# Loading the first token blocks of the first FFN during the constants phase, at a fixed SBUF address shared with the FFN's hidden region

A Trainium2 kernel in raw Bass, reviewed for correctness before it was run.

## The reference

~~~python
import numpy as np
import jax
import jax.numpy as jnp
def _softmax(x, axis=-1):
    return jax.nn.softmax(x, axis=axis)
def _gelu(x):
    return jax.nn.gelu(x, approximate=True)
def _silu(x):
    return jax.nn.silu(x)
def _sigmoid(x):
    return jax.nn.sigmoid(x)
def _layernorm(x, axis=-1, eps=1e-05):
    m = jnp.mean(x, axis=axis, keepdims=True)
    v = jnp.var(x, axis=axis, keepdims=True)
    return (x - m) / jnp.sqrt(v + eps)
def _scatter_add(tgt, idx, src, axis=0):
    return tgt.at[idx].add(src)
def _segment_sum(src, seg, n):
    return jax.ops.segment_sum(src, seg, n)
kernel_name = 'mk_macaron_d1_jaxref_r4_24a286'
def setup_inputs(seed: int=0):
    np.random.seed(seed)
    _w = jnp.asarray
    def _L0_attn_setup():
        import jax, jax.numpy as jnp
        import numpy as np
        import math
        B, T, D, H = (4, 512, 256, 16)
        HD = D // H
        ROPE_BASE = 10000.0
        def apply_rope(x):
            t, hd = (x.shape[2], x.shape[3])
            half = hd // 2
            theta = 1.0 / ROPE_BASE ** (jnp.arange(0, hd, 2, dtype=jnp.float32) / hd)
            pos = jnp.arange(1, t + 1, dtype=jnp.float32)
            ang = pos[:, None] * theta[None, :]
            ang = jnp.concatenate([ang, ang], axis=-1)
            sin, cos = (jnp.sin(ang), jnp.cos(ang))
            rot = jnp.concatenate([-x[..., half:], x[..., :half]], axis=-1)
            return x * cos[None, None, :, :] + rot * sin[None, None, :, :]
        key = jax.random.key(seed)
        ks = jax.random.split(key, 9)
        s = 1.0 / math.sqrt(D)
        return {'x': jax.random.normal(ks[0], (B, T, D), dtype=jnp.float32), 'Wq': jax.random.normal(ks[1], (D, D), dtype=jnp.float32) * s, 'bq': jax.random.normal(ks[2], (D,), dtype=jnp.float32) * 0.01, 'Wk': jax.random.normal(ks[3], (D, D), dtype=jnp.float32) * s, 'bk': jax.random.normal(ks[4], (D,), dtype=jnp.float32) * 0.01, 'Wv': jax.random.normal(ks[5], (D, D), dtype=jnp.float32) * s, 'bv': jax.random.normal(ks[6], (D,), dtype=jnp.float32) * 0.01, 'Wo': jax.random.normal(ks[7], (D, D), dtype=jnp.float32) * s, 'bo': jax.random.normal(ks[8], (D,), dtype=jnp.float32) * 0.01}
    _L0_attn_in = _L0_attn_setup()
    def _L0_ffn_setup():
        import jax, jax.numpy as jnp
        import numpy as np
        B, S, D = (4, 1024, 256)
        E, F_EXP = (16, 512)
        F_C = 2.0
        F_SH = 512
        key = jax.random.key(seed)
        ks = jax.random.split(key, 8)
        s = 0.02
        return {'hidden_states': jax.random.normal(ks[0], (B, S, D), jnp.float32), 'gate_w': jax.random.normal(ks[1], (E, D), jnp.float32) * s, 'Wg': jax.random.normal(ks[2], (E, F_EXP, D), jnp.float32) * s, 'Wu': jax.random.normal(ks[3], (E, F_EXP, D), jnp.float32) * s, 'Wd': jax.random.normal(ks[4], (E, D, F_EXP), jnp.float32) * s, 'Ws_g': jax.random.normal(ks[5], (F_SH, D), jnp.float32) * s, 'Ws_u': jax.random.normal(ks[6], (F_SH, D), jnp.float32) * s, 'Ws_d': jax.random.normal(ks[7], (D, F_SH), jnp.float32) * s}
    _L0_ffn_in = _L0_ffn_setup()
    _d = {'L0_attn_x': _L0_attn_in['x'], 'L0_attn_Wq': _L0_attn_in['Wq'], 'L0_attn_bq': _L0_attn_in['bq'], 'L0_attn_Wk': _L0_attn_in['Wk'], 'L0_attn_bk': _L0_attn_in['bk'], 'L0_attn_Wv': _L0_attn_in['Wv'], 'L0_attn_bv': _L0_attn_in['bv'], 'L0_attn_Wo': _L0_attn_in['Wo'], 'L0_attn_bo': _L0_attn_in['bo'], 'L0_ffn_gate_w': _L0_ffn_in['gate_w'], 'L0_ffn_Wg': _L0_ffn_in['Wg'], 'L0_ffn_Wu': _L0_ffn_in['Wu'], 'L0_ffn_Wd': _L0_ffn_in['Wd'], 'L0_ffn_Ws_g': _L0_ffn_in['Ws_g'], 'L0_ffn_Ws_u': _L0_ffn_in['Ws_u'], 'L0_ffn_Ws_d': _L0_ffn_in['Ws_d']}
    _x0 = _d['L0_attn_x']
    _d['L0_attn_x'] = jax.random.normal(jax.random.fold_in(jax.random.key(seed), 1), (2, 2048, 256), dtype=_x0.dtype)
    del _x0
    return _d
def reference(L0_attn_x, L0_attn_Wq, L0_attn_bq, L0_attn_Wk, L0_attn_bk, L0_attn_Wv, L0_attn_bv, L0_attn_Wo, L0_attn_bo, L0_ffn_gate_w, L0_ffn_Wg, L0_ffn_Wu, L0_ffn_Wd, L0_ffn_Ws_g, L0_ffn_Ws_u, L0_ffn_Ws_d):
    def _L0_attn_ref(x, Wq, bq, Wk, bk, Wv, bv, Wo, bo):
        import jax, jax.numpy as jnp
        import numpy as np
        import math
        B, T, D, H = (4, 512, 256, 16)
        HD = D // H
        ROPE_BASE = 10000.0
        def apply_rope(x):
            t, hd = (x.shape[2], x.shape[3])
            half = hd // 2
            theta = 1.0 / ROPE_BASE ** (jnp.arange(0, hd, 2, dtype=jnp.float32) / hd)
            pos = jnp.arange(1, t + 1, dtype=jnp.float32)
            ang = pos[:, None] * theta[None, :]
            ang = jnp.concatenate([ang, ang], axis=-1)
            sin, cos = (jnp.sin(ang), jnp.cos(ang))
            rot = jnp.concatenate([-x[..., half:], x[..., :half]], axis=-1)
            return x * cos[None, None, :, :] + rot * sin[None, None, :, :]
        b, t, d = x.shape
        h, hd = (H, HD)
        q = x @ Wq.T + bq
        k = x @ Wk.T + bk
        v = x @ Wv.T + bv
        split = lambda z: z.reshape(b, t, h, hd).transpose(0, 2, 1, 3)
        q, k, v = (split(q), split(k), split(v))
        q = apply_rope(q)
        k = apply_rope(k)
        scale = math.sqrt(hd)
        att = jnp.einsum('bhqd,bhkd->bhqk', q, k) / scale
        mask = jnp.tril(jnp.ones((t, t), dtype=bool))
        att = jnp.where(mask[None, None, :, :], att, -jnp.inf)
        att = jax.nn.softmax(att, axis=-1)
        y = jnp.einsum('bhqk,bhkd->bhqd', att, v)
        y = y.transpose(0, 2, 1, 3).reshape(b, t, d)
        y = y @ Wo.T + bo
        return y
    def _L0_ffn_ref(hidden_states, gate_w, Wg, Wu, Wd, Ws_g, Ws_u, Ws_d):
        import jax, jax.numpy as jnp
        import numpy as np
        B, S, D = (4, 1024, 256)
        E, F_EXP = (16, 512)
        F_C = 2.0
        F_SH = 512
        b, s, d = hidden_states.shape
        e = gate_w.shape[0]
        cap = int(s * F_C / e)
        logits = jnp.einsum('bsd,ed->bse', hidden_states, gate_w)
        scores = jax.nn.softmax(logits, axis=-1).transpose(0, 2, 1)
        topk_w, topk_idx = jax.lax.top_k(scores, cap)
        x_tok = jnp.take_along_axis(hidden_states[:, None, :, :], topk_idx[..., None], axis=2)
        g = jnp.einsum('becd,efd->becf', x_tok, Wg)
        u = jnp.einsum('becd,efd->becf', x_tok, Wu)
        h = jax.nn.gelu(g, approximate=False) * u
        eo = jnp.einsum('becf,edf->becd', h, Wd) * topk_w[..., None]
        offs = (jnp.arange(b) * s)[:, None, None]
        flat_idx = (topk_idx + offs).reshape(-1)
        flat = jnp.zeros((b * s, d), hidden_states.dtype)
        flat = flat.at[flat_idx].add(eo.reshape(-1, d))
        out = flat.reshape(b, s, d)
        gs = jnp.einsum('bsd,fd->bsf', hidden_states, Ws_g)
        us = jnp.einsum('bsd,fd->bsf', hidden_states, Ws_u)
        shared = jnp.einsum('bsf,df->bsd', jax.nn.gelu(gs, approximate=False) * us, Ws_d)
        return out + shared
    x = L0_attn_x
    x = x + 0.5 * _L0_ffn_ref(_layernorm(x, axis=-1), L0_ffn_gate_w, L0_ffn_Wg, L0_ffn_Wu, L0_ffn_Wd, L0_ffn_Ws_g, L0_ffn_Ws_u, L0_ffn_Ws_d)
    x = x + _L0_attn_ref(_layernorm(x, axis=-1), L0_attn_Wq, L0_attn_bq, L0_attn_Wk, L0_attn_bk, L0_attn_Wv, L0_attn_bv, L0_attn_Wo, L0_attn_bo)
    x = x + 0.5 * _L0_ffn_ref(_layernorm(x, axis=-1), L0_ffn_gate_w, L0_ffn_Wg, L0_ffn_Wu, L0_ffn_Wd, L0_ffn_Ws_g, L0_ffn_Ws_u, L0_ffn_Ws_d)
    return x
_drawn_inputs = setup_inputs
def setup_inputs(seed=0):
    import zlib
    import numpy as np
    out = dict(_drawn_inputs(seed))
    spreads = {}
    factors = {'L0_attn_bq': 58.644,
     'L0_attn_bk': 64.0,
     'L0_attn_bv': 5.7,
     'L0_attn_bo': 16.242,
     'L0_ffn_gate_w': 8.0,
     'L0_ffn_Wg': 8.0,
     'L0_ffn_Wu': 8.0,
     'L0_ffn_Wd': 8.0,
     'L0_ffn_Ws_g': 4.386,
     'L0_ffn_Ws_u': 5.078,
     'L0_ffn_Ws_d': 4.747}
    for name, (base, spread) in spreads.items():
        noise = np.random.default_rng([zlib.crc32(name.encode()), seed]).standard_normal(out[name].shape)
        drawn = base * np.exp(spread * noise) if base else spread * noise
        out[name] = jnp.asarray(drawn.astype(out[name].dtype))
    for name, factor in factors.items():
        out[name] = (out[name] * factor).astype(out[name].dtype)
    return out
~~~

## The kernel before

This version passed the check below.

Parts that the change does not touch are left out, as marked.

~~~python
from contextlib import ExitStack
import numpy as np
B, S, D = 2, 2048, 256
N = B * S
P = 128
NT = N // P
TPB = S // P
NQ = NT // 4
E, F = 16, 512
CAP = S * 2 // E
H, HD = 16, 16
VW = HD + 1
DC = D // P
FC = F // P
ROW = D + E
WQ = 16
EPS = 1e-5
SAFE_NORMS = 14000.0
NBITS = 30
class Signal:
    def __init__(self, sem, by):
        self.sem, self.by, self.base, self.total = sem, by, 0, 0
    def part(self, ins, amount):
        ins.then_inc(self.sem, amount)
        self.total += amount
    def done(self, ins):
        self.part(ins, self.by)
    def bump(self, eng):
        eng.sem_inc(self.sem, self.by)
        self.total += self.by
    def at(self, n):
        return self.sem, self.base + n * self.by
    def wait(self, eng, n):
        if n > 0:
            eng.wait_ge(*self.at(n))
class Steps:
    def __init__(self, sem, names):
        self.sem, self.names, self.K = sem, names, len(names)
        self.at = {n: k for k, n in enumerate(names)}
        assert len(self.at) == self.K
        self.next = 0
    def value(self, name, i, d=0):
        c = self.at[name] + 1 + d * self.K
        return i * self.K + c
    def wait(self, eng, name, i, d=0):
        v = self.value(name, i, d)
        if isinstance(v, int) and v <= 0:
            return
        eng.wait_ge(self.sem, v)
    def done(self, ins, name):
        assert self.names[self.next] == name, (self.names[self.next], name)
        self.next = (self.next + 1) % self.K
        ins.then_inc(self.sem, 1)
    def skip(self, eng, i, names):
        first = self.at[names[0]]
        v = i * self.K + first
        if v > 0:
            eng.wait_ge(self.sem, v)
        for n in names:
            assert self.names[self.next] == n, (self.names[self.next], n)
            self.next = (self.next + 1) % self.K
        eng.sem_inc(self.sem, len(names))
# ... lines 63 to 69 left out
class Program:
    def __init__(self, nc, ins, out):
        import concourse.bass as bass
        from concourse import mybir
        self.nc, self.bass, self.ins, self.out = nc, bass, ins, out
        self.f32, self.f32r = mybir.dt.float32, mybir.dt.float32r
        self.bf16, self.i32 = mybir.dt.bfloat16, mybir.dt.int32
        self.ACT, self.ALU, self.AX = mybir.ActivationFunctionType, mybir.AluOpType, mybir.AxisListType
        def dram(name, shape):
            return nc.dram_tensor(name, shape, self.f32, kind="Internal").ap()
        self.x1 = dram("x_after_ffn1", [N, D])
        self.x2 = dram("x_after_attn", [N, D])
        self.table = dram("token_table", [N, ROW])
        self.qk = [dram(n, [B * H * 2 * HD, S]) for n in ("q_rows", "k_rows")]
        self.shift = dram("shift", [B * H, 2, S])
    def counter(self, name, by=1):
        if name not in self.signals:
            self.signals[name] = Signal(self.own.sem(name), by)
        return self.signals[name]
    def region(self, st, name, size):
        at = self.nc.sbuf_base + -self.nc.sbuf_base % 32
        st.sb(name, [P, size // 4])
        assert self.nc.sbuf_base == at + size
        return lambda n_, shape, dt, off=0: self.nc.alloc_sbuf_tensor_at(
            f"{name}_{n_}_{self.nc.next_id()}", shape, dt, offset=at + off)
    def settle(self, eng):
        eng.sem_inc(self.settled, 1)
    def scope(self):
        st = ExitStack()
        nc = self.nc
        tag = f"{nc.next_id()}_"
        st.sb = lambda name, shape, dt=self.f32: st.enter_context(nc.sbuf_tensor(tag + name, shape, dt))
        st.ps = lambda name, shape, dt=self.f32: st.enter_context(nc.psum_tensor(tag + name, shape, dt))
        st.sem = lambda name: st.enter_context(nc.semaphore(tag + name))
        st.steps = lambda name, names: Steps(st.sem(name), names)
        return st
    def load_stack(self, eng, dst, a, head, sem):
        tab, ds = self.qk[a], self.bass.ds
        for lo, n in ((0, 2 * HD), (2 * HD, HD)) if a == 0 else ((0, HD), (HD, 2 * HD)):
            eng.dma_start(dst[lo:lo + n, :].bitcast(self.f32), tab[ds(head * (2 * HD), n), :]).then_inc(sem, 16)
    def product3(self, pe, out, w_hi, w_lo, x_hi, x_lo, start, stop):
        pe.matmul(out, w_hi, x_hi, start=start, stop=False)
        pe.matmul(out, w_hi, x_lo, start=False, stop=False)
        return pe.matmul(out, w_lo, x_hi, start=False, stop=stop)
    def load_constants(self, st):
        nc, ALU = self.nc, self.ALU
        self.ident = st.sb("ident", [P, P])
        self.tri = st.sb("tri", [P, P], self.bf16)
        self.ones = st.sb("ones", [P, P], self.bf16)
        self.ones32 = st.sb("ones32", [P, P])
        G = P // WQ
        route = st.sb("route", [P, P + G + 8 + 1 + B * E + P])
        self.spread = route[:, 0:P]
        self.own_expert = route[:, P:P + G]
        self.own_column = route[:, P + G:P + G + 8]
        self.place = route[:, P + G + 8:P + G + 9]
        self.pick = route[:, P + G + 9:P + G + 9 + B * E]
        self.same_expert = route[:, P + G + 9 + B * E:]
        self.bits = st.sb("bits", [P, NBITS], self.i32)
        self.powers = st.sb("powers", [P, NBITS])
        self.gate = st.sb("gate", [P, DC, 7 * 2 * E], self.f32r)
        self.eps = st.sb("eps", [P, 1])
        self.settled = st.sem("settled")
        with self.scope() as t, nc.Block() as blk:
            raw, gate = t.sb("raw", [P, 2 * P]), t.sb("gate_raw", [P, DC, E])
            s_in, s_id, s_gate, s_cast = t.sem("in"), t.sem("ident"), t.sem("gate_in"), t.sem("cast")
            @blk.sync
            def _(sp):
                sp.dma_start(self.ident[:, :], self.ins["c_ident"]).then_inc(s_id, 16)
                sp.dma_start(raw[:, :], self.ins["c_masks"]).then_inc(s_in, 16)
                sp.dma_start(self.bits[:, :], self.ins["c_bits"]).then_inc(s_in, 16)
                sp.dma_start(gate[:, :, :], self.ins["gate_wT"].rearrange("(c p) e -> p c e", p=P)).then_inc(s_gate, 16)
                sp.dma_start(route[:, :], self.ins["c_route"]).then_inc(s_id, 16)
                sp.wait_ge(s_id, 32)
            @blk.vector
            def _(dve):
                dve.memset(self.ones32[:, :], 1.0)
                dve.memset(self.eps[:, :], EPS)
                dve.memset(self.gate[:, :, :].bitcast(self.f32), 0.0).then_inc(s_cast, 1)
                dve.wait_ge(s_in, 32)
                for k, m in enumerate((self.tri, self.ones)):
                    dve.tensor_copy(m[:, :], raw[:, k * P:(k + 1) * P])
                dve.tensor_copy(self.powers[:, :], self.bits[:, :])
                dve.wait_ge(s_gate, 16)
                dve.wait_ge(s_cast, 1)
                at = 3 * 2 * E
                dve.tensor_copy(self.gate[:, :, at:at + E], gate[:, :, :]).then_inc(s_cast, 1)
                dve.wait_ge(s_cast, 2)
                dve.tensor_tensor(self.gate[:, :, at + E:at + 2 * E], gate[:, :, :], self.gate[:, :, at:at + E].bitcast(self.f32),
                                  ALU.subtract).then_inc(s_cast, 1)
                dve.wait_ge(s_cast, 3)
    def ffn(self, x, out):
        nc, ALU, ACT, AX, bass = self.nc, self.ALU, self.ACT, self.AX, self.bass
        f32, f32r, bf16 = self.f32, self.f32r, self.bf16
        J, NI, W = NQ, NQ + E, 4 * P
        KN = 6
        with self.scope() as t, nc.Block() as blk:
            KB = 1024
            region = lambda name, size: self.region(t, name, size)
            columns_at = [region(f"columns{h}", 32 * KB) for h in range(2)]
            weights_at = [region(f"weights{k}", 24 * KB) for k in range(2)]
            hidden_at = region("hidden", 32 * KB)
            XT = [columns_at[h]("XT", [P, J, DC, W], f32r) for h in range(2)]
            wts = [weights_at[k]("wts", [P, 6, DC * F], f32r) for k in range(2)]
            xn_all = weights_at[0]("xn", [P, KN, 4, D], f32)
            hT = [hidden_at(f"hT{h}", [P, 2, FC, W], f32r, 16 * KB * h) for h in range(2)]
            xq_all = hidden_at("xq", [P, J, 4, D], f32)
            raw = [t.sb("raw_g", [P, DC, F]), t.sb("raw_u", [P, DC, F]), t.sb("raw_d", [P, FC, D])]
            gl, hf = t.sb("gl", [P, 2, W]), t.sb("hf", [P, 2, W])
            eo = t.sb("eo", [P, 2, 4, D])
            xr = t.sb("xr", [P, 2, 4, ROW])
            wt = t.sb("wt", [P, 2, 4])
            scores = t.sb("scores", [P, 4, B, 4, E])
            rows = t.sb("rows", [P, 4, P])
            idx = t.sb("idx", [P, E, B, CAP // P], self.i32)
            st6, mv = t.sb("st6", [P, 2, 4, 6]), t.sb("mv", [P, 2, 4, 2])
            std, rstd, shift = (t.sb(n_, [P, 2, 4]) for n_ in ("std", "rstd", "shift"))
            mx = t.sb("mx", [P, NT])
            cand, either, drop = (t.sb(n_, [P, 1], self.i32) for n_ in ("cand", "either", "drop"))
            ge, cnt = t.sb("ge", [P, 4 * P], bf16), t.sb("cnt", [P, 1])
            pGU = t.ps("pGU", [P, 4, W])
            pD = t.ps("pD", [P, 2, 2, D])
            pX, pC = t.ps("pX", [P, W]), t.ps("pC", [P, W])
            spare = xr[:, :, :, :].rearrange("p k q w -> p k (q w)")
            lg, dif, ex = (spare[:, k, o:o + NT * E].rearrange("p (t e) -> p t e", e=E)
                           for k, o in ((0, 0), (0, NT * E), (1, 0)))
            lgT = spare[:, 1, NT * E:NT * E + W]
            pL = lambda b: pD[:, b, :, :].rearrange("p r d -> p (r d)")
            by_tile = lambda b: (pX, pC)[b][:, :].rearrange("p (t h e) -> p t e h", h=2, e=E)
            pT = lambda q, c: pGU[:, 2 * (q % 2) + c, :]
            pG, pU = (lambda b: pGU[:, b, :]), (lambda b: pGU[:, 2 + b, :])
            turned = lambda c: (pX, pC)[c][:, :]
            xq = lambda q: xq_all[:, q, :, :]
            xn = lambda q: xn_all[:, q % KN, :, :]
            def weight(k, w, h):
                return wts[k][:, 2 * w + h, :].rearrange("p (c f) -> p c f", c=FC if w == 2 else DC)
            slot = lambda s: 1 if s < J else s % 2
            column = lambda s: s if s < J else s % 2
            sig = self.counter
            s_x = [sig(f"x{q}", 16) for q in range(J)]
            s_raw = [sig(f"raw{w}", 16) for w in range(3)]
            s_stored = [sig(f"stored{k}", 16) for k in range(KN)]
            s_scores = sig("scores_stored", 16 * 4 * B)
            s_res = [sig(f"res{k}", 16) for k in range(2)]
            s_so = [sig(f"shared_out{k}", 16) for k in range(2)]
            s_rows = [sig(f"gathered{k}", 64) for k in range(2)]
            s_sc = [sig(f"scattered{k}", 64) for k in range(2)]
            s_lg, s_lgT = sig("pe_lg"), sig("act_lgT")
            s_LT, s_L, s_turned, s_T, s_G, s_U, s_D, s_tot, s_rpe = (sig("pe_" + n_) for n_ in
                ("LT", "L", "rows", "T", "G", "U", "D", "tot", "route"))
            s_std, s_xn, s_xh, s_ex, s_gelu, s_hh, s_wh, s_tok = (sig("act_" + n_) for n_ in
                ("std", "xn", "xh", "ex", "gelu", "hh", "wh", "tok"))
            s_st6, s_mv, s_rstd, s_shift, s_xl, s_soft, s_rowed, s_mul, s_hl, s_ev, s_wl, s_wt, s_dif, s_cnt, s_v, s_go, s_hot, s_idx = (
                sig("dve_" + n_) for n_ in ("stats", "mv", "rstd", "shift", "xl", "soft", "rows", "mul", "hl", "ev", "wl", "wt",
                                            "dif", "cnt", "route", "go", "hot", "idx"))
            s_wls = sig("pool_wl")
            hooks = [(1, h) for h in "cfg"] + [(s, h) for s in range(2, J + 1) for h in "abcdefg"]
            search = {at: n for n, at in enumerate(hooks[:NBITS])}
            TE = TPB * E
            G = P // WQ
            NG = E // G
            FAR, ROUND = 4096.0, float(3 << 22)
            diag = t.sb("diag", [P, B * E])
            thr, need = t.sb("thr", [P, B, E]), t.sb("need", [P, B, E])
            gt, eq, sel = (t.sb(n_, [P, B, TPB, E], bf16) for n_ in ("gt", "eq", "sel"))
            hi, lo = t.sb("hi", [P, B * TE], bf16), t.sb("lo", [P, B * TE], bf16)
            own = t.sb("own", [P, B, NG, WQ, G])
            found = t.sb("found", [P, B, NG, 2, G])
            best = t.sb("best", [P, 1], self.i32)
            rank, quot = spare[:, 0, 0:B * TE], spare[:, 0, B * TE:2 * B * TE]
# ... lines 240 to 351 left out
                s_rpe.done(m)
            def spread_rows(t_):
                t_.wait_ge(*s_go.at(7))
                s_rpe.done(t_.matmul(pC[:, :], self.spread, own[:, :, :, :, :].rearrange("p b n w g -> p (b n w g)"),
                                     start=True, stop=True))
            R = J - 2
            route_dve = {(R - 1, "g"): [thresholds], (R, "a"): [masks], (R, "b"): [needed], (R, "d"): [select], (R, "e"): [slots],
                         (R, "f"): [digits], (R, "g"): [lambda v: low_digit(v, 0)],
                         (R + 1, "a"): [lambda v: high_digit(v, 0)],
                         (R + 1, "f"): [lambda v: columns_of(v, 0), lambda v: low_digit(v, 1)],
                         (R + 1, "g"): [lambda v: high_digit(v, 1)],
                         (R + 2, "f"): [lambda v: columns_of(v, 1)], (R + 3, "a"): [rows_of]}
            route_act = {(R + 1, 0): [lambda a: times_tile(a, 0, 0), lambda a: times_tile(a, 0, 1)],
                         (R + 1, 1): [lambda a: times_tile(a, 0, 2)], (R + 1, 2): [lambda a: times_tile(a, 0, 3)],
                         (R + 2, 0): [lambda a: times_tile(a, 1, 0), lambda a: times_tile(a, 1, 1)],
                         (R + 2, 1): [lambda a: times_tile(a, 1, 2)], (R + 2, 2): [lambda a: times_tile(a, 1, 3)]}
            route_pe = {(R - 1, "g"): [spread_thresholds], (R, "a"): [counts], (R, "b"): [lambda t_: ranks(t_, eq, 3)],
                        (R, "d"): [lambda t_: ranks(t_, sel, 4)], (R + 1, "e"): [lambda t_: tokens_of(t_, 0)],
                        (R + 2, "g"): [lambda t_: tokens_of(t_, 1)], (R + 2, "d"): [spread_rows]}
            quads = lambda a_: a_.rearrange("(q t p) d -> q p t d", t=4, p=P)
            tv, xv, ov = quads(self.table[:, 0:D]), quads(x), quads(out)
            shared_src = [self.ins[n_].rearrange("(c p) f -> p c f", p=P) for n_ in ("WsgT", "WsuT", "WsdT")]
            expert_src = [self.ins[n_].rearrange("e (c p) f -> e p c f", p=P) for n_ in ("WgT", "WuT", "WdT")]
            def split_hi(a, k, w):
                s_wh.done(a.activation(weight(k, w, 0), raw[w][:, :, :], ACT.Copy))
            def split_lo(eng, k, w, by):
                by.done(eng.tensor_tensor(weight(k, w, 1), raw[w][:, :, :], weight(k, w, 0).bitcast(f32), ALU.subtract))
            @blk.sync
            def _(sp):
                def load_x(q):
                    s_x[q].done(sp.dma_start(xq(q), xv[q]))
                def load_weight(e, w):
                    s_wl.wait(sp, 3 * (e - 1) + w + 1)
                    s_raw[w].done(sp.dma_start(raw[w][:, :, :], expert_src[w][e]))
                def load_residual(d):
                    s_so[d % 2].wait(sp, d // 2)
                    s_res[d % 2].done(sp.dma_start(eo[:, d % 2, :, :], xv[d]))
                load_x(0)
                load_x(1)
                for w in range(3):
                    s_raw[w].done(sp.dma_start(raw[w][:, :, :], shared_src[w]))
                for q in range(2, J):
                    load_x(q)
                load_residual(0)
                load_residual(1)
                for w in range(3):
                    sp.wait_ge(*s_wls.at(w + 1))
                    s_raw[w].done(sp.dma_start(raw[w][:, :, :], expert_src[w][0]))
                sp.wait_ge(*s_soft.at(B))
                with nc.allow_non_contiguous_dma(reason="64-byte rows"):
                    for b in range(B):
                        for j in range(4):
                            s_scores.part(sp.dma_start(self.table[:, D:ROW].rearrange("(b j t p) e -> b j p t e", b=B, t=4, p=P)[b][j],
                                                       scores[:, j, b, :, :]), 16)
                load_residual(2)
                load_residual(3)
                for w in range(3):
                    load_weight(1, w)
                for d in range(4, J):
                    load_residual(d)
                for e in range(2, E):
                    for w in range(3):
                        load_weight(e, w)
            @blk.tensor
            def _(t_):
                def turn_x(q):
                    t_.wait_ge(*s_xn.at(q + 1))
                    s_xh.wait(t_, 2 * (q - 1))
                    s_xl.wait(t_, 2 * (q - 1))
                    for j in range(4):
                        for c in range(DC):
                            m = t_.transpose(pT(q, c)[:, j * P:(j + 1) * P], xn(q)[:, j, c * P:(c + 1) * P], self.ident[:, :])
                    s_LT.done(m)
                def logits(q):
                    t_.wait_ge(*s_xl.at(2 * (q + 1)))
                    b, r = q // 4, q % 4
# ... lines 428 to 445 left out
                def gu(s, f, hook={}):
                    i = s - 1
                    n, k, col = 4 * i + f, slot(i), column(i)
                    if f == 0:
                        s_xl.wait(t_, 2 * max(i + 1, J))
                        if i < J:
                            t_.wait_ge(*s_wls.at(2))
                        else:
                            s_wl.wait(t_, 3 * (i - J) + 2)
                    for w, (ps, user, by) in enumerate(((pG, s_gelu, s_G), (pU, s_mul, s_U))):
# ... lines 456 to 464 left out
                def down(s, h, hook={}):
                    d = s - 2
                    k = slot(d)
                    if h == 0:
                        t_.wait_ge(*s_hl.at(4 * (d + 1)))
                        if d < J:
                            t_.wait_ge(*s_wls.at(3))
                        else:
                            s_wl.wait(t_, 3 * (d - J) + 3)
                        if d == 0:
# ... lines 475 to 501 left out
                for s in range(1, J + 1):
                    gu(s, 0, {(0, 1): "a"} if s > 1 else {(0, 0): "l"})
                    gu(s, 1, {(0, 1): "b"} if s > 1 else {})
                    if s == 1:
                        t_.wait_ge(*s_soft.at(B))
# ... lines 507 to 510 left out
                    if 1 < s < J:
                        down(s, 0, {(0, 1): "c", (1, 3): "d"})
                        down(s, 1, {(3, 2): "e"})
                    gu(s, 2, {(1, 0): "f"} if s > 1 else {(0, 1): "c"})
                    gu(s, 3, {(0, 1): "g"} if s > 1 else {(0, 0): "f", (1, 1): "g"})
                down(J, 0, {(0, 1): "c", (1, 3): "d"})
                down(J, 1, {(3, 2): "e"})
# ... lines 518 to 535 left out
            def _(a):
# ... lines 537 to 540 left out
                def normalize(q):
# ... lines 542 to 545 left out
                    for j in range(4):
                        m = a.activation(xn(q)[:, j, :], xq(q)[:, j, :], ACT.Identity, bias=shift[:, q % 2, j:j + 1],
                                         scale=rstd[:, q % 2, j:j + 1])
                    s_xn.done(m)
# ... lines 550 to 576 left out
                def split(item, w):
# ... lines 578 to 582 left out
                    elif w < 2:
                        s_U.wait(a, 4 * (item - 1))
                    else:
                        s_D.wait(a, 2 * (item - 1))
                    split_hi(a, slot(item), w)
# ... lines 588 to 626 left out
            def _(v):
                def statistics(q):
                    v.wait_ge(*s_x[q].at(1))
                    s_mv.wait(v, q - 1)
                    for j in range(4):
                        m = v.bn_stats(st6[:, q % 2, j, :], xq(q)[:, j, :])
                    s_st6.done(m)
                    v.wait_ge(*s_st6.at(q + 1))
# ... lines 635 to 666 left out
                def decide(n):
                    v.wait_ge(*s_tot.at(n + 1))
                    link(v, v.scalar_tensor_tensor(drop[:, :], pC[:, 0:1], float(CAP), self.powers[:, n:n + 1], ALU.is_lt, ALU.mult))
                    if n == NBITS - 1:
                        link(v, v.tensor_tensor(best[:, :], cand[:, :], drop[:, :], ALU.bitwise_xor))
                    else:
                        link(v, v.tensor_tensor(cand[:, :], either[:, :], drop[:, :], ALU.bitwise_xor))
                def side(s, h):
                    n = search.get((s, h))
                    if n is not None:
                        if n == 0:
                            link(v, v.tensor_copy(cand[:, :], self.bits[:, 0:1]))
                        else:
                            decide(n - 1)
                        s_cnt.done(v.tensor_scalar(ge[:, :], rows[:, :, :].rearrange("p j k -> p (j k)"), cand[:, :].bitcast(f32),
                                                   None, ALU.is_ge, ALU.add, accum_out=cnt[:, :]))
                        if n + 1 < NBITS:
                            link(v, v.tensor_tensor(either[:, :], cand[:, :], self.bits[:, n + 1:n + 2], ALU.bitwise_or))
                    elif hooks.index((s, h)) == NBITS if (s, h) in hooks else False:
                        decide(NBITS - 1)
                    for step in route_dve.get((s, h), []):
# ... lines 688 to 704 left out
                def evacuate(s, h):
                    d = s - 2
                    k = d % 2
                    if h == 0:
                        if d < J:
                            v.wait_ge(*s_res[k].at(d // 2 + 1))
                        else:
                            s_so[k].wait(v, J // 2)
                            s_sc[k].wait(v, (d - J) // 2)
                            s_wt.wait(v, d - J + 1)
                    v.wait_ge(*s_D.at(2 * d + h + 1))
                    for r in range(2):
                        q = 2 * h + r
                        if d < J:
                            m = v.scalar_tensor_tensor(eo[:, k, q, :], pD[:, h, r, :], 0.5, eo[:, k, q, :], ALU.mult, ALU.add)
                        else:
                            m = v.tensor_scalar(eo[:, k, q, :], pD[:, h, r, :], wt[:, k, q:q + 1], 0.5, ALU.mult, ALU.mult)
                    s_ev.done(m)
# ... lines 723 to 804 left out
            def _(g):
# ... lines 806 to 815 left out
                def scatter(item):
                    k, e = item % 2, item - J
                    if e == 0:
                        for n_ in range(2):
                            s_so[n_].wait(g, J // 2)
                    else:
                        s_sc[1 - k].wait(g, (e - 1) // 2 + 1)
                    rows_ = idx[:, e, :, :].rearrange("p b h -> p (b h)")
# ... lines 824 to 857 left out
    def projections(self, st, x):
        nc, ALU, ACT, bass, AX = self.nc, self.ALU, self.ACT, self.bass, self.AX
        f32, f32r, bf16, sig = self.f32, self.f32r, self.bf16, self.counter
        J, W, KS = NQ, 4 * P, 3
        with self.scope() as t, nc.Block() as blk:
# ... lines 863 to 866 left out
            head_of = t.sb("head_of", [P, 32], bf16)
            xq = t.sb("xq", [P, 3, 4, D])
            xn = t.sb("xn", [P, 2, 4, D])
            st6, mv = t.sb("st6", [P, 2, 4, 6]), t.sb("mv", [P, 2, 4, 2])
# ... lines 871 to 892 left out
            def _(sp):
                def load(q):
                    s_xn.wait(sp, q - 2)
                    s_x[q % 3].done(sp.dma_start(xq[:, q % 3, :, :], xv[q]))
                def store(n):
                    q, a_ = n // 2, n % 2
# ... lines 899 to 905 left out
                load(0)
                s_w.done(sp.dma_start(raw[:, :, 0:2 * D], self.ins["WqkT"].rearrange("(c p) f -> p c f", p=P)))
                s_w.done(sp.dma_start(raw[:, :, 2 * D:], self.ins["WvT"].rearrange("(c p) f -> p c f", p=P)))
                load(1)
                s_c.done(sp.dma_start(bias[:, :], self.ins["b_rows"]))
                s_c.done(sp.dma_start(trig[:, :, :], self.ins["c_rope"]))
                load(2)
                sp.wait_ge(*s_clear.at(1))
# ... lines 914 to 978 left out
            def _(a):
# ... lines 980 to 983 left out
                def normalize(q):
                    a.wait_ge(*s_shift.at(q + 1))
                    s_T.wait(a, 2 * (q - 1))
                    for j in range(4):
                        m = a.activation(xn[:, q % 2, j, :], xq[:, q % 3, j, :], ACT.Identity, bias=shift[:, q % 2, j:j + 1],
                                         scale=rstd[:, q % 2, j:j + 1])
                    s_xn.done(m)
# ... lines 991 to 1036 left out
            def _(v):
                def statistics(q):
                    s_x[q % 3].wait(v, q // 3 + 1)
                    s_mv.wait(v, q - 1)
                    for j in range(4):
                        m = v.bn_stats(st6[:, q % 2, j, :], xq[:, q % 3, j, :])
                    s_st6.done(m)
                    v.wait_ge(*s_st6.at(q + 1))
# ... lines 1045 to 1131 left out
    def exact_shift(self):
        nc, ALU, ACT, bass, AX = self.nc, self.ALU, self.ACT, self.bass, self.AX
        KR, NEG = 3 * HD, -1e30
        OFF = S - P
# ... lines 1136 to 1224 left out
    def load_head(self, sp, g, hh):
        k, pair, base = g % 2, hh // 2, 64 * (hh % 2)
        if hh == 0:
            for n in range(3):
                units = 2 * NQ // B if g < 4 else 2 * NQ
                self.s_rows[n].wait(sp, (units - n + 2) // 3)
        head, loaded = g * 4 + hh, self.s_ld[k][pair]
        for a_, dst in enumerate((self.sq, self.sk)):
            for lo, n in ((0, 2 * HD), (2 * HD, HD)) if a_ == 0 else ((0, HD), (HD, 2 * HD)):
                loaded.part(sp.dma_start(dst[base + lo:base + lo + n, k, pair, :].bitcast(self.f32),
                                         self.qk[a_][head * 2 * HD:head * 2 * HD + n, :]), 16)
# ... lines 1236 to 1239 left out
    def attention(self, x, out):
        nc, ALU, ACT, bass = self.nc, self.ALU, self.ACT, self.bass
        f32, f32r, sig = self.f32, self.f32r, self.counter
        NG, GH = B * H // 4, 4
        QB = S // 512
        KR = 3 * HD + 2
        GB = NG // B
        NP = 4
        with self.scope() as t, nc.Block() as blk:
# ... lines 1249 to 1256 left out
            yT = [t.sb(f"yT{h}", [P, DC, 512], f32r) for h in range(2)]
            xq, ob = t.sb("xq", [P, 2, 4, D]), t.sb("ob", [P, 2, 4, D])
            pS = t.ps("pS", [P, 3, 2, 512])
            pO = t.ps("pO", [P, 512])
            pT = t.ps("pT", [P, 512])
            work = [(g, qb, kt) for g in range(NG) for qb in range(QB) for kt in range(4 * qb + 4)]
            NS = len(work)
            GS = NS // NG
# ... lines 1265 to 1277 left out
            for m, at in ((4, 9), (5, 17), (6, 29)):
                for r, piece in enumerate(pieces):
                    side[7 * GS + at + r] = (m, *piece)
            assert len(side) == 42
            order = []
            for n in range(NS + 3):
# ... lines 1284 to 1299 left out
            def _(sp):
                def residual(m):
                    if m >= 2:
                        s_free.wait(sp, place[m - 2, "B", 3] + 1)
                    s_xin[m % 2].done(sp.dma_start(xq[:, m % 2, :, :], quads(x)[m]))
                def store(m):
                    sp.wait_ge(*s_free.at(place[m, "B", 3] + 1))
# ... lines 1307 to 1310 left out
                for hh in range(GH):
                    self.load_head(sp, 1, hh)
                    self.load_shift(sp, 1, hh)
                s_w.done(sp.dma_start(raw[:, :, :], self.ins["WoT"].rearrange("(c p) f -> p c f", p=P)))
                for k in range(2):
                    s_b.done(sp.dma_start(bias[:, k, :], self.ins["b_qkvo"][0:1, (2 + k) * D:(3 + k) * D].partition_broadcast(P)))
                residual(0)
                residual(1)
# ... lines 1319 to 1336 left out
            def _(t_):
# ... lines 1338 to 1370 left out
                def project(m_, kind, r):
                    s_free.wait(t_, place[m_, kind, r])
                    if kind == "A":
                        s_y.wait(t_, (QB * GB) * (m_ // QB) + QB * (GB - 1) + m_ % QB + 1)
                        for q in range(4):
                            m = t_.transpose(pT[:, q * P:(q + 1) * P], yb[:, 4 * m_ + q, r * P:(r + 1) * P], self.ident[:, :])
                    else:
                        t_.wait_ge(*s_wh.at(2))
                        t_.wait_ge(*s_yT.at(2 * (2 * m_ + 2)))
# ... lines 1380 to 1420 left out
            def _(v):
# ... lines 1422 to 1453 left out
                def with_bias(m):
                    s_xin[m % 2].wait(v, m // 2 + 1)
                    s_xb.done(v.tensor_tensor(xq[:, m % 2, :, :], xq[:, m % 2, :, :],
                                              bias[:, 1, :].unsqueeze(1).to_broadcast([P, 4, D]), ALU.add))
                def add(m, j):
# ... lines 1459 to 1461 left out
                    v.wait_ge(*s_side.at(place[m, "B", j] + 1))
                    s_free.done(v.tensor_tensor(ob[:, m % 2, j, :], pT[:, 0:D], xq[:, m % 2, j, :], ALU.add))
                def project(m, kind, r):
                    if kind == "A":
                        if r == 0:
                            with_bias(m)
                        split(m, r)
                    else:
                        add(m, r)
                v.wait_ge(*s_w.at(1))
                s_wh.done(v.tensor_copy(wo[0][:, :, :], raw[:, :, :]))
                v.wait_ge(*s_wh.at(1))
                s_wh.done(v.tensor_tensor(wo[1][:, :, :], raw[:, :, :], wo[0][:, :, :].bitcast(f32), ALU.subtract))
                for n in range(NS + 3):
                    if n - 1 in number:
                        copy(n - 1)
                    if n in side:
                        project(*side[n])
                    if n - 3 in number:
                        heads_of(n - 3)
                for piece in pieces:
                    project(7, *piece)
    def attn(self, x, out):
        sig = self.counter
        with self.scope() as st:
            self.unsafe = st.sb("unsafe", [1, 1], self.i32)
            self.sq_at, self.sk_at = (self.region(st, n_, 32 * 1024) for n_ in ("sq", "sk"))
            self.sq = self.sq_at("rows", [P, 2, 2, S], self.f32r)
            self.sk = self.sk_at("rows", [P, 2, 2, S], self.f32r)
            self.s_clear = sig("pool_clear")
            self.vres = st.sb("vres", [P, NT, H * VW + 16])
            self.rows_at = self.region(st, "rows", 32 * 1024)
            self.s_rows = [sig(f"rows_stored{k}", 64) for k in range(3)]
            self.s_ld = [[sig(f"loaded{k}{pair}", 16 * 10) for pair in range(2)] for k in range(2)]
            self.projections(st, x)
            self.exact_shift()
            self.attention(x, out)
def build(nc, ins, out):
    prog = Program(nc, ins, out)
    with prog.scope() as st:
        prog.own, prog.signals = st, {}
        prog.load_constants(st)
        prog.ffn(ins["x"], prog.x1)
        prog.attn(prog.x1, prog.x2)
        prog.ffn(prog.x2, out)
def layout(inputs):
    a = {k: np.asarray(v) for k, v in inputs.items()}
    p = np.arange(P)
    same = (p[:, None] % E == p[None, :] % E) & (p[:, None] // (P // B) == p[None, :] // (P // B))
    masks = np.concatenate([p[:, None] <= p[None, :], np.ones((P, P))], 1).astype(np.float32)
    be = np.arange(B * E)
    pick = p[:, None] == ((be // E) * (P // B) + be % E)[None, :]
    route = np.concatenate([p[:, None] // 8 == p[None, :] // 8, p[:, None] % 8 == np.arange(P // WQ)[None, :],
                            p[:, None] % 8 == np.arange(8)[None, :], p[:, None], pick, same], 1).astype(np.float32)
    theta = (np.float32(1.0) / np.power(np.float32(10000.0), np.arange(0, HD, 2, dtype=np.float32) / np.float32(HD))).astype(np.float32)
    ang = (np.arange(1, S + 1, dtype=np.float32)[:, None] * theta[None, :]).astype(np.float64)
    rope = np.stack([np.cos(ang), np.sin(ang)]).astype(np.float32)
    HF = HD // 2
    by_half = lambda w: w.reshape(H, 2, HF, -1).transpose(1, 0, 2, 3).reshape(D, -1)
    t = lambda w: np.ascontiguousarray(w.T)
    te = lambda w: np.ascontiguousarray(np.transpose(w, (0, 2, 1)))
    return {
        "x": a["L0_attn_x"].reshape(N, D),
        "WqkT": np.ascontiguousarray(np.concatenate([by_half(a["L0_attn_Wq"]), by_half(a["L0_attn_Wk"])], 0).T),
        "b_rows": np.ascontiguousarray(np.concatenate([by_half(a["L0_attn_bq"]), by_half(a["L0_attn_bk"])]).reshape(4, P).T),
        "WvT": t(a["L0_attn_Wv"]), "WoT": t(a["L0_attn_Wo"]),
        "b_qkvo": np.concatenate([a["L0_attn_bq"], a["L0_attn_bk"], a["L0_attn_bv"], a["L0_attn_bo"]]).reshape(1, 4 * D),
        "gate_wT": t(a["L0_ffn_gate_w"]),
        "WgT": te(a["L0_ffn_Wg"]), "WuT": te(a["L0_ffn_Wu"]), "WdT": te(a["L0_ffn_Wd"]),
        "WsgT": t(a["L0_ffn_Ws_g"]), "WsuT": t(a["L0_ffn_Ws_u"]), "WsdT": t(a["L0_ffn_Ws_d"]),
        "c_ident": np.eye(P, dtype=np.float32),
        "c_masks": masks, "c_route": route,
        "c_bits": np.ascontiguousarray(np.broadcast_to(1 << np.arange(NBITS - 1, -1, -1), (P, NBITS))).astype(np.int32),
        "c_rope": np.ascontiguousarray(np.tile(rope.transpose(2, 0, 1), (H, 1, 1))),
    }
def kernel(**inputs):
    import concourse.bacc as bacc
    from concourse import mybir
    from concourse.bass_utils import run_bass_kernel_spmd
    nc = bacc.Bacc("TRN2", target_bir_lowering=False, num_devices=1)
    arrays = layout(inputs)
    ins = {n: nc.dram_tensor(n, a.shape, mybir.dt.from_np(a.dtype), kind="ExternalInput").ap()
           for n, a in arrays.items()}
    out = nc.dram_tensor("out", [N, D], mybir.dt.float32, kind="ExternalOutput").ap()
    build(nc, ins, out)
    r = run_bass_kernel_spmd(nc, [arrays], core_ids=[0])
    return r.results[0]["out"].reshape(B, S, D)
~~~

## The change

The change starts the first two 512-token loads of `x` while the constants are still loading, so that the first FFN's layer norm does not wait for them after the phase change. A tensor `first_x` is placed 112 KiB above the SBUF base, exactly where the FFN later puts `xq`, and an assert ties the two addresses together. The loads signal the same `x0` and `x1` counters that the FFN waits on. The FFN skips its own first two loads when `first=EARLY`, and the second FFN keeps the old path.

~~~diff
--- before.py
+++ after.py
@@ -15,8 +15,10 @@
 ROW = D + E
 WQ = 16
 EPS = 1e-5
 SAFE_NORMS = 14000.0
+XQ_AT = 112 * 1024
+EARLY = 2
 NBITS = 30
 class Signal:
     def __init__(self, sem, by):
         self.sem, self.by, self.base, self.total = sem, by, 0, 0
@@ -129,18 +131,26 @@
         self.powers = st.sb("powers", [P, NBITS])
         self.gate = st.sb("gate", [P, DC, 7 * 2 * E], self.f32r)
         self.eps = st.sb("eps", [P, 1])
         self.settled = st.sem("settled")
+        at = nc.sbuf_base + -nc.sbuf_base % 32 + XQ_AT
+        self.first_x = nc.alloc_sbuf_tensor_at("first_x", [P, EARLY, 4, D], self.f32, offset=at)
+        self.x_at = at
         with self.scope() as t, nc.Block() as blk:
             raw, gate = t.sb("raw", [P, 2 * P]), t.sb("gate_raw", [P, DC, E])
             s_in, s_id, s_gate, s_cast = t.sem("in"), t.sem("ident"), t.sem("gate_in"), t.sem("cast")
             @blk.sync
             def _(sp):
+                def load_x(q):
+                    self.counter(f"x{q}", 16).done(sp.dma_start(self.first_x[:, q, :, :], self.ins["x"].rearrange("(q t p) d -> q p t d", t=4, p=P)[q]))
+                load_x(0)
                 sp.dma_start(self.ident[:, :], self.ins["c_ident"]).then_inc(s_id, 16)
                 sp.dma_start(raw[:, :], self.ins["c_masks"]).then_inc(s_in, 16)
                 sp.dma_start(self.bits[:, :], self.ins["c_bits"]).then_inc(s_in, 16)
                 sp.dma_start(gate[:, :, :], self.ins["gate_wT"].rearrange("(c p) e -> p c e", p=P)).then_inc(s_gate, 16)
                 sp.dma_start(route[:, :], self.ins["c_route"]).then_inc(s_id, 16)
+                for q in range(1, EARLY):
+                    load_x(q)
                 sp.wait_ge(s_id, 32)
             @blk.vector
             def _(dve):
                 dve.memset(self.ones32[:, :], 1.0)
@@ -157,9 +167,9 @@
                 dve.wait_ge(s_cast, 2)
                 dve.tensor_tensor(self.gate[:, :, at + E:at + 2 * E], gate[:, :, :], self.gate[:, :, at:at + E].bitcast(self.f32),
                                   ALU.subtract).then_inc(s_cast, 1)
                 dve.wait_ge(s_cast, 3)
-    def ffn(self, x, out):
+    def ffn(self, x, out, first=0):
         nc, ALU, ACT, AX, bass = self.nc, self.ALU, self.ACT, self.AX, self.bass
         f32, f32r, bf16 = self.f32, self.f32r, self.bf16
         J, NI, W = NQ, NQ + E, 4 * P
         KN = 6
@@ -167,13 +177,15 @@
             KB = 1024
             region = lambda name, size: self.region(t, name, size)
             columns_at = [region(f"columns{h}", 32 * KB) for h in range(2)]
             weights_at = [region(f"weights{k}", 24 * KB) for k in range(2)]
+            hidden_base = nc.sbuf_base + -nc.sbuf_base % 32
             hidden_at = region("hidden", 32 * KB)
             XT = [columns_at[h]("XT", [P, J, DC, W], f32r) for h in range(2)]
             wts = [weights_at[k]("wts", [P, 6, DC * F], f32r) for k in range(2)]
             xn_all = weights_at[0]("xn", [P, KN, 4, D], f32)
             hT = [hidden_at(f"hT{h}", [P, 2, FC, W], f32r, 16 * KB * h) for h in range(2)]
+            assert first == 0 or self.x_at == hidden_base
             xq_all = hidden_at("xq", [P, J, 4, D], f32)
             raw = [t.sb("raw_g", [P, DC, F]), t.sb("raw_u", [P, DC, F]), t.sb("raw_d", [P, FC, D])]
             gl, hf = t.sb("gl", [P, 2, W]), t.sb("hf", [P, 2, W])
             eo = t.sb("eo", [P, 2, 4, D])
@@ -198,9 +210,9 @@
             by_tile = lambda b: (pX, pC)[b][:, :].rearrange("p (t h e) -> p t e h", h=2, e=E)
             pT = lambda q, c: pGU[:, 2 * (q % 2) + c, :]
             pG, pU = (lambda b: pGU[:, b, :]), (lambda b: pGU[:, 2 + b, :])
             turned = lambda c: (pX, pC)[c][:, :]
-            xq = lambda q: xq_all[:, q, :, :]
+            xq = lambda q: (self.first_x if q < first else xq_all)[:, q, :, :]
             xn = lambda q: xn_all[:, q % KN, :, :]
             def weight(k, w, h):
                 return wts[k][:, 2 * w + h, :].rearrange("p (c f) -> p c f", c=FC if w == 2 else DC)
             slot = lambda s: 1 if s < J else s % 2
@@ -385,10 +397,10 @@
                     s_raw[w].done(sp.dma_start(raw[w][:, :, :], expert_src[w][e]))
                 def load_residual(d):
                     s_so[d % 2].wait(sp, d // 2)
                     s_res[d % 2].done(sp.dma_start(eo[:, d % 2, :, :], xv[d]))
-                load_x(0)
-                load_x(1)
+                for q in range(first, 2):
+                    load_x(q)
                 for w in range(3):
                     s_raw[w].done(sp.dma_start(raw[w][:, :, :], shared_src[w]))
                 for q in range(2, J):
                     load_x(q)
@@ -1500,9 +1512,9 @@
     prog = Program(nc, ins, out)
     with prog.scope() as st:
         prog.own, prog.signals = st, {}
         prog.load_constants(st)
-        prog.ffn(ins["x"], prog.x1)
+        prog.ffn(ins["x"], prog.x1, first=EARLY)
         prog.attn(prog.x1, prog.x2)
         prog.ffn(prog.x2, out)
 def layout(inputs):
     a = {k: np.asarray(v) for k, v in inputs.items()}
~~~

## The check

The check is the build for the chip, then a run in the instruction-level simulator with its race detector on. The run must end, and the outputs must be finite and agree with the reference within bounds. The ways it can end:

A. it passes
B. a data race: two accesses to the same memory (SBUF, PSUM or DRAM) that nothing orders, a PSUM bank conflict among them
C. a semaphore race: a wait that different increments can meet, or an increment or clear that is not ordered with a wait and can change what the wait sees
D. deadlock or hang: instructions wait on each other for ever, whether the build finds the cycle, the simulator stops, or the run times out
E. NaN or inf turns up in an output or on the way
F. wrong values: finite, but they differ from the reference by more than the check allows
G. a read of memory that was never written or still holds another tile's data, or an access out of bounds
H. the build refuses the kernel: no space, an operand or instruction that the hardware rules do not allow, or a check of the builder such as low-precision accumulation
I. the chip stops the program with an error

## The review, before the run

**Address.** `load_constants` takes `nc.sbuf_base` rounded up to 32, plus `XQ_AT`, after `eps`, its last lasting tensor. The FFN then places two 32 KiB column regions and two 24 KiB weight regions: 64 + 48 = 112 KiB. `raw` and `gate` of the constants scope are released in between. So `self.x_at == hidden_base` holds, and the build asserts it. What remains is whether `alloc_sbuf_tensor_at` leaves `sbuf_base` alone for an offset above it. Earlier uses all lie inside reserved regions, so they do not prove this. A moved base would stop the build.

**Overlap while in flight.** `first_x` covers 2 × 4 × 256 × 4 B = 8 KiB from base + 112 KiB. The constants scope holds only `raw` (1 KiB) and `gate_raw` (128 B) at the base. In the FFN, XT, `wts` and `xn` lie below 112 KiB, and `raw_g` onwards lies above the 32 KiB hidden region. Only `xq` and `hT` share these bytes. `hT` was already laid over blocks 0 to 3, with ordering through the same readers, so that is unchanged.

**Shape and handle.** `first_x[:, q, :, :]` is [P, 4, D], and the source uses the same rearrangement as `quads(x)`. The `xq` lambda sends writer and readers to the same handle for q < 2. Block strides are 4 KiB in both tensors.

**Counts.** `prog.signals` is set before `load_constants`, and `counter` allocates from `self.own`, so x0 and x1 outlive the inner scope. In the first FFN each gets one increment of 16, from the early load, since `range(first, 2)` is empty. `v.wait_ge(*s_x[q].at(1))` asks for 16. Blocks 2 to 7 load as before. Totals after the first FFN match the old ones. The second FFN has `first=0`, loads all eight blocks and reads `xq_all`.

**Rebasing.** `Signal.base` is moved in lines not shown. If that happened at FFN entry, x0 would have base 16 and the wait would ask for 32, a hang. The visible openings of `ffn`, `scope`, `counter` and `build` contain no rebase, so the end of a phase is the natural place.

**Ident and route.** This place needed the most work. Formerly the x0 load was issued after `sp.wait_ge(s_id, 32)`, which also ordered `ident` before `turn_x(0)` through SP, DVE and ACT. Now x0 is issued before `ident`, so that chain is gone. If leaving a Block did not join the engines, SP's wait on `s_id` alone would not order PE's read of `ident`. The old kernel indicates that it does join them. The FFN's sync function ends at `load_weight(e, w)` with no wait for the scatters. In the visible part of `projections`, `load(0)` reads `x1` with `s_xn.wait(sp, -2)`, which emits nothing. Without a join that would already have been a race on `x1`. With the join, SP's wait covers `ident` and `route`, and DVE's waits cover the masks, bits and gate.

**DMA crossing a Block.** x1 may still be flying at the join. x0 and x1 each have their own counter with one DMA, so 16 means all of it landed, as the DMA page of the Trainium skill requires. `s_rows` and `s_ld` in attention already belong to the outer phase and are shared between its Blocks.

**ACT normalize.** It follows DVE statistics through the shift signal, as before. Numerics do not change.

**Semaphore lifetime.** x0 and x1 are allocated while the inner scope's four semaphores are open and outlive them. Only a strictly stack-like allocator would object.

**Names.** `at` inside the DVE function is a local and does not disturb `self.x_at`.

Least trusted: the early counter totals against the unseen rebase, then the Block join.

A 85%, B 4%, C 2%, D 4%, E 0.5%, F 1%, G 0.5%, H 2.5%, I 0.5%

Forecast: A

## The result

The version passed the check. It also gave the right result on a Trainium2 chip.

## An earlier try

An earlier version of this change read memory that it had not written, or went out of bounds:

~~~text
RuntimeError: Attempt to read data for sbuf tensor hidden_xq_107_108 (id: 30) accessed memory that's potentially conflicting with
  - first_x_50 (line 136, 
~~~

From that version to this one:

~~~diff
--- before.py
+++ after.py
@@ -127,27 +127,27 @@
         self.place = route[:, P + G + 8:P + G + 9]
         self.pick = route[:, P + G + 9:P + G + 9 + B * E]
         self.same_expert = route[:, P + G + 9 + B * E:]
         self.bits = st.sb("bits", [P, NBITS], self.i32)
         self.powers = st.sb("powers", [P, NBITS])
         self.gate = st.sb("gate", [P, DC, 7 * 2 * E], self.f32r)
         self.eps = st.sb("eps", [P, 1])
         self.settled = st.sem("settled")
         at = nc.sbuf_base + -nc.sbuf_base % 32 + XQ_AT
-        first_x = nc.alloc_sbuf_tensor_at("first_x", [P, EARLY, 4, D], self.f32, offset=at)
+        self.first_x = nc.alloc_sbuf_tensor_at("first_x", [P, EARLY, 4, D], self.f32, offset=at)
         self.x_at = at
         with self.scope() as t, nc.Block() as blk:
             raw, gate = t.sb("raw", [P, 2 * P]), t.sb("gate_raw", [P, DC, E])
             s_in, s_id, s_gate, s_cast = t.sem("in"), t.sem("ident"), t.sem("gate_in"), t.sem("cast")
             @blk.sync
             def _(sp):
                 def load_x(q):
-                    self.counter(f"x{q}", 16).done(sp.dma_start(first_x[:, q, :, :], self.ins["x"].rearrange("(q t p) d -> q p t d", t=4, p=P)[q]))
+                    self.counter(f"x{q}", 16).done(sp.dma_start(self.first_x[:, q, :, :], self.ins["x"].rearrange("(q t p) d -> q p t d", t=4, p=P)[q]))
                 load_x(0)
                 sp.dma_start(self.ident[:, :], self.ins["c_ident"]).then_inc(s_id, 16)
                 sp.dma_start(raw[:, :], self.ins["c_masks"]).then_inc(s_in, 16)
                 sp.dma_start(self.bits[:, :], self.ins["c_bits"]).then_inc(s_in, 16)
                 sp.dma_start(gate[:, :, :], self.ins["gate_wT"].rearrange("(c p) e -> p c e", p=P)).then_inc(s_gate, 16)
                 sp.dma_start(route[:, :], self.ins["c_route"]).then_inc(s_id, 16)
                 for q in range(1, EARLY):
                     load_x(q)
                 sp.wait_ge(s_id, 32)
@@ -205,19 +205,19 @@
             spare = xr[:, :, :, :].rearrange("p k q w -> p k (q w)")
             lg, dif, ex = (spare[:, k, o:o + NT * E].rearrange("p (t e) -> p t e", e=E)
                            for k, o in ((0, 0), (0, NT * E), (1, 0)))
             lgT = spare[:, 1, NT * E:NT * E + W]
             pL = lambda b: pD[:, b, :, :].rearrange("p r d -> p (r d)")
             by_tile = lambda b: (pX, pC)[b][:, :].rearrange("p (t h e) -> p t e h", h=2, e=E)
             pT = lambda q, c: pGU[:, 2 * (q % 2) + c, :]
             pG, pU = (lambda b: pGU[:, b, :]), (lambda b: pGU[:, 2 + b, :])
             turned = lambda c: (pX, pC)[c][:, :]
-            xq = lambda q: xq_all[:, q, :, :]
+            xq = lambda q: (self.first_x if q < first else xq_all)[:, q, :, :]
             xn = lambda q: xn_all[:, q % KN, :, :]
             def weight(k, w, h):
                 return wts[k][:, 2 * w + h, :].rearrange("p (c f) -> p c f", c=FC if w == 2 else DC)
             slot = lambda s: 1 if s < J else s % 2
             column = lambda s: s if s < J else s % 2
             sig = self.counter
             s_x = [sig(f"x{q}", 16) for q in range(J)]
             s_raw = [sig(f"raw{w}", 16) for w in range(3)]
             s_stored = [sig(f"stored{k}", 16) for k in range(KN)]
~~~

## Why

**Two names for the same bytes.** This is the one point on which two runs differ. `first_x` and `xq_all` both cover the first 8 KiB of the hidden region. The earlier try wrote blocks 0 and 1 through `first_x` and read them through `xq_all`. The simulator refused the read of `hidden_xq_107_108` as "potentially conflicting with" `first_x_50`. This version keeps the handle as `self.first_x` and reads through `(self.first_x if q < first else xq_all)[:, q, :, :]`, so writer and readers share one tensor. Nothing else changed between the two.

**Address.** `at` is taken after `eps`, the last lasting SBUF tensor. 2 × 32 KiB + 2 × 24 KiB = 112 KiB, which is `XQ_AT`. The line `assert first == 0 or self.x_at == hidden_base` stands before `xq_all` is allocated. The earlier try's error already names that tensor, so the assert held there too. A lasting `st.sb` added after `at` would move the hidden base and stop the build (not run).

**Neighbours while the loads fly.** The constants' own scratch is 1 KiB plus 128 B at the base, far below 112 KiB. In the FFN lines printed, only `xq_all` and `hT` lie on these bytes.

**`hT` written over the early blocks.** `gu(1, 0)` waits `s_xl.wait(t_, 2 * max(i + 1, J))`, that is 16 counts, two for each of eight blocks. `turn_x(q)` waits for `s_xn.at(q + 1)`, after ACT has read `xq(q)`. Provided the cut lines make each block's `xl` from its transposes, every read of `xq` precedes the first gate product, and so the first `hT` value. The diff does not touch these waits.

**Counts.** x0 and x1 get one increment of 16 each, in `load_constants`. `for q in range(first, 2)` is then empty, and `statistics` waits `s_x[q].at(1)`. Totals per FFN stay as they were. Leaving the old `load_x(0)` in place would let the first 16 release the readers while a second DMA rewrites the block. `EARLY = 3` would do the same to block 2, since `range(2, J)` ignores `first` (neither run). The counters come from `self.own`, so they outlive the constants scope.

**Ident.** In the old order x0 was issued after `sp.wait_ge(s_id, 32)`. Now `load_x(0)` comes before even the `ident` load, so x0's arrival says nothing of `ident`. In the lines printed, what is left on SP is that wait followed by the end of the Block. The pass with the race detector on fits engines being joined there. The FFN's wait for x0 is no ground for dropping that wait.

**Not settled.** The place where `Signal.base` moves is left out; the pass shows only that it does not fall between the early loads and the FFN's waits in a harmful way. Whether the joining of Blocks alone orders `ident`, or another line helps, is not separated by any run. No time is shown, so the gain is unknown.

## On a chip

This version also gave the right result on a Trainium2 chip, so for this input little is left open beyond timings that one run did not meet. Each early load has its own counter and one DMA, and by the Trainium skill's "DMA: Bandwidth & Descriptors" the full 16 then means that all the data has landed. What a chip would have returned for the earlier try is not run; its refusal was the simulator's.

## The review in hindsight

The forecast was right. The step that matters most is the line under "Shape and handle": "The `xq` lambda sends writer and readers to the same handle for q < 2." The earlier try failed on exactly that point. The count argument, one increment of 16 against `at(1)` with `range(first, 2)` empty, was also sound on the lines printed.

There are two real flaws. The handle was noted in passing, as a matter of shape. The review did not say that equal addresses are not enough, since the simulator can refuse to read through one tensor bytes that were written through another.

It also closed the reuse by `hT` with "ordering through the same readers, so that is unchanged" and quoted no line; its "blocks 0 to 3" holds for the first `hT` alone, since the two of 16 KiB cover all eight blocks. `s_xl.wait(t_, 2 * max(i + 1, J))` in `gu`, with `turn_x`'s wait on `s_xn`, would have supported it.

## What to carry to other kernels

When a load is moved ahead of the phase that declares its buffer, matching the address is not enough: read the bytes through the tensor that wrote them, or the simulator can refuse the read as the earlier try shows. Check that nothing else uses those bytes while the load is in flight. Then count the increments again and make sure the old load is gone for exactly the blocks that moved. Finally, ask which other data was ordered only because the load used to come after a wait, and find what orders it now.
